# A change to a kernel

A Trainium2 kernel in raw Bass. Each change is traced through the code before it is run; then its result is given, and at the end why.

## The inputs

From the reference program:

~~~python
kernel_name = 'mk_seq_preln_d2_jaxref_r8_551a5b'
~~~

The reference program's inputs, by name, type and shape:

~~~text
L0_attn_x: float32 [4, 512, 128]
L0_attn_norm_m_w: float32 [128]
L0_attn_in_proj_w: float32 [512, 128]
L0_attn_conv_w: float32 [256, 1, 4]
L0_attn_conv_b: float32 [256]
L0_attn_x_proj_w: float32 [33, 256]
L0_attn_dt_w: float32 [256, 1]
L0_attn_dt_b: float32 [256]
L0_attn_A_log: float32 [256, 16]
L0_attn_D_skip: float32 [256]
L0_attn_out_proj_w: float32 [128, 256]
L0_attn_norm_attn_w: float32 [128]
L0_attn_q_w: float32 [128, 128]
L0_attn_k_w: float32 [64, 128]
L0_attn_v_w: float32 [64, 128]
L0_attn_o_w: float32 [128, 128]
L0_attn_norm_ffn_w: float32 [128]
L0_attn_gate_w: float32 [341, 128]
L0_attn_up_w: float32 [341, 128]
L0_attn_down_w: float32 [128, 341]
L0_ffn_W_fc: float32 [512, 128]
L0_ffn_ln_w: float32 [512]
L0_ffn_ln_b: float32 [512]
L0_ffn_W_proj: float32 [128, 512]
L1_attn_W_in: float32 [128, 512]
L1_attn_conv_w: float32 [4, 1, 256]
L1_attn_conv_b: float32 [256]
L1_attn_W_x: float32 [256, 96]
L1_attn_W_dt: float32 [64, 256]
L1_attn_b_dt: float32 [256]
L1_attn_A_log: float32 [256, 16]
L1_attn_D: float32 [256]
L1_attn_W_out: float32 [256, 128]
L1_ffn_router_w: float32 [128, 8]
L1_ffn_router_b: float32 [8]
L1_ffn_w1: float32 [8, 128, 1024]
L1_ffn_w2: float32 [8, 512, 128]
~~~

## The kernel

This version passes the check below. Parts that the changes do not touch are left out, as marked.

~~~python
from contextlib import ExitStack
import concourse.bass as bass
from concourse import mybir
P = 128
F32 = mybir.dt.float32
BF16 = mybir.dt.bfloat16
ALU = mybir.AluOpType
ACT = mybir.ActivationFunctionType
AX = mybir.AxisListType
LN_EPS = 1e-5
RMS_EPS = 1e-6
QUANT_EPS = 1e-6
# ... lines 13 to 16 left out
YLAG = 3
PER = {}
SETUP_DONE = []
def build(nc, d, sorted_rows, out):
    SEQS, D, T = d["xT"].shape
    TAPS = d["m0_cw"].shape[2]
    STATE = d["m0_Alog"].shape[2]
    HALVES = d["m0_Alog"].shape[0]
# ... lines 25 to 28 left out
    E = d["w1"].shape[0]
    MOE_H = d["w2"].shape[1]
    MB = MOE_H // P
    QB = T // P
    HD = D // N_HEADS
    SCALE = float(HD) ** -0.5
    BCR = 2 * STATE
    G = SEQS * QB
# ... lines 37 to 39 left out
    DTR = {0: 1, 1: d["m1_dtT"].shape[0]}
    assert D == P and T == 512 and HALVES == 2
    with ExitStack() as ctx:
        def sb(name, shape, dt=F32):
            return ctx.enter_context(nc.sbuf_tensor(name, shape, dt))
        bank = ctx.enter_context(nc.psum_tensor("bank", [P, 8, T], F32))
        sems = {}
# ... lines 47 to 58 left out
        pick = sb("pick", [3 * BCR, BCR, P], BF16)
        eminus = sb("eminus", [P, E])
        token_id = sb("token_id", [P, G])
        earlier = sb("earlier", [P, P])
# ... lines 63 to 69 left out
        M = []
        for m in range(2):
            M.append(dict(
                win=sb(f"m{m}_win_s", [P, 2 * HALVES * P]), cw=sb(f"m{m}_cw_s", [P, HALVES, TAPS]),
                cb=sb(f"m{m}_cb_s", [P, HALVES]),
                wx=sb(f"m{m}_wx_s", [P, HALVES, DTR[m] + BCR]), wdt=sb(f"m{m}_wdt_s", [DTR[m], HALVES * P]),
                db=sb(f"m{m}_db_s", [P, HALVES]), A=sb(f"m{m}_A_s", [P, HALVES, STATE]),
# ... lines 77 to 84 left out
        wgate = sb("wgate", [P, FFN_H])
        wup = sb("wup", [P, FFN_H])
        wdown = sb("wdown", [P, FB, D])
        fc = sb("fc", [P, MH * P])
        proj = sb("proj", [P, MH, D])
        lnw = sb("lnw", [P, MH])
        lnb = sb("lnb", [P, MH])
        projw = sb("projw", [P, MH, D])
        projb = sb("projb", [P, 1])
        router = sb("router", [P, E])
        router_b = sb("router_b", [P, E])
        w1 = sb("w1", [P, E, 2 * MOE_H])
        w2 = sb("w2", [P, E, MB, D])
        xin = sb("xin", [P, T])
# ... lines 99 to 109 stand in the diff
        yd = du
        dbu = sb("dbu", [P, 2, HALVES, T])
        hst = sb("hst", [P, HBUF, HALVES, T])
# ... lines 113 to 118 stand in the diff
        rstd_d = sb("rstd_d", [P, T])
        qs = sb("qs", [P, T])
        ks = sb("ks", [P, T])
        vs = sb("vs", [P, QB, D])
        nmax = sb("nmax", [P, N_HEADS * QB])
        psums = sb("psums", [P, QB, N_HEADS])
        rsums = sb("rsums", [P, QB, N_HEADS])
        attT = qs
        h1 = sb("h1", [P, T])
        gs = sb("gs", [P, 4, T])
        gc = sb("gc", [P, 4, T])
        prob, probT = gs, gc
        x1 = sb("x1", [P, T])
        att = x1[:].rearrange("p (j n) -> p j n", j=QB)
        x2 = sb("x2", [P, T])
        x3 = sb("x3", [P, SEQS, T])
# ... lines 135 to 153 left out
        upto = in_gc(E, G)
        place = in_gc(E, G)
        starts = in_gc(E, G)
        tiles_of = sb("tiles_of", [P, E])
        tiles_upto = sb("tiles_upto", [P, E])
        tiles_before = sb("tiles_before", [P, E])
        row_f = sb("row_f", [P, G])
        row_of = sb("row_of", [P, G], mybir.dt.uint32)
        past = in_gc(NT, E)
        expert_f = sb("expert_f", [P, NT])
        expert_of = sb("expert_of", [P, NT], mybir.dt.int32)
        target = sb("target", [P, 2], mybir.dt.uint32)
        trows = hc[:].rearrange("p a h t -> p (a h t)")[:, 0:G * ROW].rearrange("p (g w) -> p g w", w=ROW)
        srows = hc[:].rearrange("p a h t -> p (a h t)")[:, 0:NT * ROW].rearrange("p (g w) -> p g w", w=ROW)
# ... lines 168 to 174 stand in the diff
        MBANK, DBANK = 0, 6
        TILES = N_HEADS * QB
        for name, per in (
                ("first_loaded", 0), ("early_loaded", 0), ("late_loaded", 0), ("w_loaded", 0), ("setup_dve", 0), ("setup_act", 0), ("setup_pe", 0),
                ("x_loaded", 16), ("even_stored", 16), ("odd_stored", 16), ("xkeep", 1),
                ("ln_centered", 1), ("ln_squared", 1), ("ln_var", 1), ("ln_logged", 1), ("ln_rstd", 1), ("ln_done", 1),
                ("rms_squared", 1), ("rms_var", 1), ("rms_logged", 1), ("rms_rstd", 1), ("rms_done", 1),
                ("dn_squared", 1), ("dn_var", 1), ("dn_logged", 1), ("dn_rstd", 1), ("dn_done", 1), ("dn_centered", 1),
                ("raw", 2), ("tap", TAPS * HALVES), ("z", 2), ("xs", 2), ("zs", 2), ("proj", 1), ("dtrows", 1),
                ("hi", 1), ("rest", 1), ("mid", 1), ("midcopy", 1), ("lo", 1), ("dtp", 2),
                ("spabs", 2), ("spmax", 2), ("spexp", 1), ("spln", 1), ("delta", 1), ("du", 1),
                ("bbc", STATE), ("cbc", STATE), ("dA", 2 * STATE), ("ccopy", STATE),
                ("dbu", STATE), ("scan", 2 * STATE), ("hc", STATE), ("yacc", STATE),
                ("yd", 2), ("yg", 2), ("out", 1), ("res", 1),
# ... lines 189 to 191 left out
                ("attT", 1), ("o_mm", 1), ("h1", 1),
# ... lines 193 to 195 left out
                ("x2", 1),
("router_mm", 1), ("router_c", 1), ("xrow_mm", SEQS), ("xrow", SEQS), ("logit_mm", 1), ("stats", G),
                ("meanvar", G), ("mlog", 1), ("rstd", 1), ("lscaled", 1), ("lbiased", 1), ("lmax", 1), ("lsub", 1),
                ("lexp", 1), ("lsum", 1), ("eqm", 1), ("cand", 1), ("first", 1), ("onehot", 1), ("count_mm", 1),
                ("route", 0), ("rows_made", 0), ("row_of", 1), ("experts", 1), ("scattered", 16), ("blanked", 16),
                ("srows_first", 16), ("srows_rest", 16),
                ("nrow", 1), ("xT_mm", 1), ("xT", 1), ("ea_mm", 1), ("eg_mm", 1), ("es", 1), ("ey", 1),
                ("eyT_mm", 1), ("eyT", 1), ("down_e", 1), ("target", 1), ("orow", 1)):
            PER[name] = per
            sems[name] = ctx.enter_context(nc.semaphore(name))
        def nth(i, name, k=1):
            return i * PER[name] + k
        STORED = ("even_stored", "odd_stored")
        FIRST_TILES = 4
# ... lines 210 to 215 stand in the diff
            return t[:, k, :] if isinstance(k, int) else t[:, bass.ds(k, 1), :].rearrange("p o t -> p (o t)")
        first = [(dst[:], d[key]) for dst, key in ((center, "center"), (mean_d, "mean_d"), (norm_m, "norm_m"))]
        def weights_of(m):
            return [(M[m]["win"][:], d[f"m{m}_win"]), (M[m]["cw"][:], d[f"m{m}_cw"]),
                    (M[m]["cb"][:], d[f"m{m}_cb"]),
                    (M[m]["A"][:], d[f"m{m}_Alog"].rearrange("h p n -> p h n")),
                    (M[m]["wx"][:], d[f"m{m}_wx"].rearrange("(h p) n -> p h n", p=P)),
                    (M[m]["wdt"][:], d[f"m{m}_dtT"]),
                    (M[m]["db"][:], d[f"m{m}_db"]),
                    (M[m]["dskip"][:], d[f"m{m}_D"]),
                    (M[m]["wo"][:], d[f"m{m}_wo"].rearrange("(h p) n -> p h n", p=P))]
        early = weights_of(0) + [(pick[:], d["pick"]), (ident[:], d["ident"])]
        late = weights_of(1)
        late += [(dst[:], d[key]) for dst, key in (
            (mean_h, "mean_h"), (causal, "causal"), (ident16, "ident16"), (eminus, "eminus"), (token_id, "token_id"),
            (earlier, "earlier"), (new_expert, "new_expert"), (tile_starts, "tile_starts"), (tile_id, "tile_id"),
# ... lines 232 to 242 left out
        def _(sp):
# ... lines 244 to 258 left out
            with sp.Fori(2, SEQS) as k:
# ... lines 260 to 266 left out
        def _(pool):
# ... lines 268 to 271 left out
            def mamba(c, side):
                for step in range(HEAD):
                    side(step)
                for n in range(STATE):
                    side(HEAD + n)
                    pool.wait_ge(sems["scan"], nth(c, "scan", 2 * n + 2))
# ... lines 278 to 280 left out
                    pool.tensor_tensor(hc[:, n % 4], hst[:, n % HBUF],
                                       csb[:, n % CBUF:n % CBUF + 1, :].to_broadcast([P, HALVES, T]),
# ... lines 283 to 286 left out
            with pool.Fori(1, SEQS - 1) as k:
                mamba(2 * k, lambda step: None)
                mamba(2 * k + 1, lambda step: ff_side(k, step))
            mamba(2 * SEQS - 2, lambda step: None)
            ff_side(SEQS - 1, 7)
            mamba(2 * SEQS - 1, lambda step: None)
# ... lines 293 to 305 left out
        def _(act):
            def exp_A_log(m):
                act.activation(M[m]["A"][:], M[m]["A"][:], ACT.Exp).then_inc(sems["setup_act"], 1)
            act.preload_act_table_set(EXP_LN)
            act.wait_ge(sems["setup_dve"], 1)
            def inverse_root(norm, i, var_bank, eps, tile):
                act.wait_ge(sems[norm + "_var"], nth(i, norm + "_var"))
                act.activation(tile[:], bank[:, var_bank, :], ACT.Ln, bias=eps[:]).then_inc(sems[norm + "_logged"], 1)
                act.wait_ge(sems[norm + "_logged"], nth(i, norm + "_logged"))
                act.activation(tile[:], tile[:], ACT.Exp, scale=-0.5).then_inc(sems[norm + "_rstd"], 1)
            def head_square(c, centered=0):
                act.wait_ge(sems["ln_centered"], nth(c, "ln_centered"))
                act.activation(rstd_m[:], bank[:, centered, :], ACT.Square).then_inc(sems["ln_squared"], 1)
            def head_norm(c, m, k):
                inverse_root("ln", c, 1, eps_ln, rstd_m)
                if m == 0:
# ... lines 322 to 339 stand in the diff
                    if follower and follower[1] == 0:
                        if step == 3:
                            head_square(follower[0], 4)
                        if step == 4:
                            inverse_root("ln", follower[0], 5, eps_ln, rstd_m)
                        if step == 5:
                            act.wait_ge(sems["ln_done"], nth(follower[0], "ln_done"))
                            act.activation(rstd_m[:], xl_of(follower[0])[:], ACT.Square) \
                                .then_inc(sems["rms_squared"], 1)
                        if step == 6:
                            inverse_root("rms", follower[2], 5, eps_rms, rstd_m)
                w = M[m]
                bc0 = 0 if m == 0 else DTR[1]
                dt0 = BCR if m == 0 else 0
# ... lines 354 to 356 left out
                act.activation(parts[0:BCR, :], bank[bc0:bc0 + BCR, 0, :], ACT.Copy).then_inc(sems["hi"], 1)
                side(0)
                act.wait_ge(sems["mid"], nth(c, "mid"))
                act.activation(parts[BCR:2 * BCR, :], mid[:], ACT.Copy).then_inc(sems["midcopy"], 1)
# ... lines 361 to 372 left out
                act.wait_ge(sems["delta"], nth(c, "delta"))
                act.wait_ge(sems["spmax"], nth(c, "spmax", 2))
                for n in range(STATE):
                    act.wait_ge(sems["cbc"], nth(c, "cbc", n + 1))
                    if n >= CBUF:
                        act.wait_ge(sems["hc"], nth(c, "hc", n - CBUF + 1))
                    act.activation(csb[:, n % CBUF], bank[:, 1, :], ACT.Copy).then_inc(sems["ccopy"], 1)
                    for h in range(HALVES):
                        if n >= 1:
                            act.wait_ge(sems["scan"], nth(c, "scan", 2 * n - 1 + h))
                        act.activation(bank[:, 2 + h, :], delta[:, h], ACT.Exp,
                                       scale=w["A"][:, h, n:n + 1]).then_inc(sems["dA"], 1)
                    if follower and follower[1] == 1 and n == STATE - 1:
                        head_square(follower[0])
                    norm_ahead(HEAD + n)
                    side(HEAD + n)
# ... lines 389 to 395 stand in the diff
                if step == 0:
                    act.wait_ge(sems["res"], nth(side_res(k), "res"))
                    act.activation(rstd_d[:], h0[:], ACT.Square).then_inc(sems["dn_squared"], 1)
                    if not (isinstance(k, int) and k == 0):
                        keep_x()
                    inverse_root("dn", 4 * k, DBANK + 1, eps_rms, rstd_d)
                if step == 1:
                    act.wait_ge(sems["q_mm"], nth(k, "q_mm"))
                    act.activation(qs[:], bank[:, DBANK, :], ACT.Copy, scale=SCALE).then_inc(sems["q_copy"], 1)
                if step == 2:
                    act.wait_ge(sems["v_mm"], nth(k, "v_mm"))
                    act.activation(vs[:], bank[:, DBANK, :].rearrange("p (j n) -> p j n", j=QB), ACT.Copy) \
                        .then_inc(sems["v_copy"], 1)
# ... lines 409 to 435 left out
            def ff_side(k, step):
                if step == 0:
                    act.wait_ge(sems["h1"], nth(k, "h1"))
                    act.activation(rstd_d[:], h1[:], ACT.Square).then_inc(sems["dn_squared"], 1)
                    inverse_root("dn", 4 * k + 1, DBANK + 1, eps_rms, rstd_d)
                if step == 1:
                    for j, rows in enumerate(FFN_ROWS):
                        act.wait_ge(sems["gate_mm"], nth(k, "gate_mm", j + 1))
                        act.activation(gs[0:rows, j], bank[0:rows, DBANK + j % 2, :], ACT.Silu) \
# ... lines 445 to 456 left out
                if step in (16, 17):
                    for j in range(MH // 2 * (step - 16), MH // 2 * (step - 15)):
                        act.wait_ge(sems["gcen"], nth(k, "gcen", j + 1))
                        act.activation(gs[:, j], gc[:, j], ACT.Square).then_inc(sems["gsq"], 1)
                if step == 19:
                    inverse_root("dn", 4 * k + 3, DBANK + 1, eps_ln, rstd_d)
            def side_res(k):
                return 0 if isinstance(k, int) and k == 0 else 2 * k - 1
            def beside_attention(k, follower):
                mamba(2 * k, 1, lambda step: attention_side(k, step), follower)
            def beside_ff(k):
                mamba(2 * k + 1, 0, lambda step: ff_side(k, step), (2 * k + 2, 1, k))
            head_square(0)
# ... lines 470 to 476 stand in the diff
            exp_A_log(1)
            mamba(1, 0, lambda step: attention_side(0, step))
            for step in range(SIDE_STEPS):
# ... lines 480 to 486 stand in the diff
            beside_attention(SEQS - 1, None)
            for step in range(SIDE_STEPS):
# ... lines 489 to 495 stand in the diff
            act.activation(router_c[:], bank[:, 4, 0:E], ACT.Copy).then_inc(sems["router_c"], 1)
            act.wait_ge(sems["res"], nth(2 * SEQS - 1, "res"))
            for b in range(SEQS):
                act.wait_ge(sems["xrow_mm"], nth(0, "xrow_mm", b + 1))
                act.activation(trows[:, QB * b:QB * b + QB, 0:D], bank[:, b, :].rearrange("p (j n) -> p j n", n=D),
                               ACT.Copy).then_inc(sems["xrow"], 1)
            act.wait_ge(sems["meanvar"], nth(0, "meanvar", G))
            act.activation(trows[:, :, RSTD], meanvar[:, :, 1], ACT.Ln, bias=eps_ln[:]).then_inc(sems["mlog"], 1)
            act.wait_ge(sems["mlog"], 1)
            act.activation(trows[:, :, RSTD], trows[:, :, RSTD], ACT.Exp, scale=-0.5).then_inc(sems["rstd"], 1)
            act.wait_ge(sems["lsub"], 1)
            act.activation(le[:], lg[:], ACT.Exp).then_inc(sems["lexp"], 1)
            def turned(i, s):
                act.wait_ge(sems["xT_mm"], nth(i, "xT_mm"))
                act.activation(xT[:, s], bank[:, 0, 0:P], ACT.Copy).then_inc(sems["xT"], 1)
            def silu_of(i, s, reused):
                act.wait_ge(sems["ea_mm"], nth(i, "ea_mm"))
                if reused:
                    act.wait_ge(sems["ey"], nth(i - 2, "ey"))
                act.activation(es[:, s], bank[:, 1 + s, :], ACT.Silu).then_inc(sems["es"], 1)
            def hidden_turned(i, s, reused):
# ... lines 517 to 519 left out
                act.activation(eyT[:, s], bank[:, 5, :], ACT.Copy).then_inc(sems["eyT"], 1)
# ... lines 521 to 538 left out
        def _(dve):
# ... lines 540 to 542 left out
            dve.memset(one_col[:], 1.0).then_inc(sems["setup_dve"], 1)
            def convolve(c, m):
                for k in reversed(range(TAPS)):
                    back = TAPS - 1 - k
                    for h in range(HALVES):
                        weight = M[m]["cw"][:, h, k:k + 1]
# ... lines 549 to 556 left out
            def minus_A(m):
                dve.wait_ge(sems["setup_act"], m + 1)
                dve.tensor_scalar(M[m]["A"][:], M[m]["A"][:], -1.0, None, ALU.mult)
            def ternary_weights():
# ... lines 561 to 563 left out
                    ins.then_inc(sems["setup_dve"], 1)
                    last[0] += 1
                    dve.wait_ge(sems["setup_dve"], last[0])
# ... lines 567 to 569 left out
                dve.wait_ge(sems["setup_pe"], 1)
# ... lines 571 to 573 left out
                for i, v in enumerate((fcv, prv)):
                    step_done(dve.tensor_scalar(qtmp, v, thr[:, i:i + 1], None, ALU.is_gt))
                    step_done(dve.tensor_scalar(qtmp2, v, thr[:, 2 + i:3 + i], None, ALU.is_lt))
                    step_done(dve.tensor_tensor(v, qtmp, qtmp2, ALU.subtract))
                for j in range(MH):
                    step_done(dve.tensor_scalar(projw[:, j, :], proj[:, j, :], lnw[:, j:j + 1], None, ALU.mult))
                SETUP_DONE.append(last[0])
            def head_ln(c, m, centered=0):
                dve.wait_ge(sems["ln_rstd"], nth(c, "ln_rstd"))
                dve.tensor_tensor(xl_of(c)[:] if m == 0 else xn[1][:], bank[:, centered, :], rstd_m[:], ALU.mult) \
                    .then_inc(sems["ln_done"], 1)
            def head_rms(c, m, k):
                if m == 0:
                    dve.wait_ge(sems["rms_rstd"], nth(k, "rms_rstd"))
                    dve.scalar_tensor_tensor(xn[0][:], xl_of(c)[:], norm_m[:], rstd_m[:], ALU.mult, ALU.mult) \
                        .then_inc(sems["rms_done"], 1)
            def mamba(c, m, k, side, follower=None):
                def norm_ahead(step):
# ... lines 592 to 608 stand in the diff
                    dve.tensor_scalar(sp_max[:, h], bank[:, 2 + h, :], w["db"][:, h:h + 1], 0.0, ALU.add, ALU.max) \
                        .then_inc(sems["spmax"], 1)
                side(1)
                dve.wait_ge(sems["spmax"], nth(c, "spmax", 2))
                dve.wait_ge(sems["spln"], nth(c, "spln"))
                dve.tensor_tensor(delta[:], sp_max, sp_abs, ALU.add).then_inc(sems["delta"], 1)
                dve.wait_ge(sems["delta"], nth(c, "delta"))
                dve.tensor_tensor(du[:], delta[:], xs[:], ALU.mult).then_inc(sems["du"], 1)
                dve.wait_ge(sems["du"], nth(c, "du"))
                def input_of(n):
                    dve.wait_ge(sems["bbc"], nth(c, "bbc", n + 1))
                    dve.tensor_tensor(dbu[:, n % 2], du[:], bank[:, 0:1, :].to_broadcast([P, HALVES, T]),
                                      ALU.mult).then_inc(sems["dbu"], 1)
                input_of(0)
                for step in range(2, HEAD):
                    norm_ahead(step)
                    side(step)
                for n in range(STATE):
                    norm_ahead(HEAD + n)
                    side(HEAD + n)
                    if n + 1 < STATE:
                        if n >= 1:
                            dve.wait_ge(sems["scan"], nth(c, "scan", 2 * n))
                        input_of(n + 1)
                    dve.wait_ge(sems["dbu"], nth(c, "dbu", n + 1))
                    if n >= HBUF:
                        dve.wait_ge(sems["hc"], nth(c, "hc", n - HBUF + 1))
                    for h in range(HALVES):
# ... lines 637 to 642 stand in the diff
                    convolve(*follower[:2])
                dve.wait_ge(sems["yacc"], nth(c, "yacc", STATE))
                for h in range(HALVES):
                    dve.scalar_tensor_tensor(yd[:, h], xs[:, h], w["dskip"][:, h:h + 1], bank[:, 4 + h, :],
                                             ALU.mult, ALU.add).then_inc(sems["yd"], 1)
                for h in range(HALVES):
                    dve.wait_ge(sems["yd"], nth(c, "yd", h + 1))
                    dve.tensor_tensor(yd[:, h], yd[:, h], zs[:, h], ALU.mult).then_inc(sems["yg"], 1)
                dve.wait_ge(sems["out"], nth(c, "out"))
                dst, res = (h0[:], xl_of(c)[:]) if m == 0 else (seq(x3, k), x2[:])
                dve.tensor_tensor(dst, bank[:, 1, :], res, ALU.add).then_inc(sems["res"], 1)
            def attention_side(k, step):
                if step == 0:
                    dve.wait_ge(sems["dn_rstd"], nth(4 * k, "dn_rstd"))
# ... lines 657 to 667 left out
                if step == SIDE_STEPS - 1:
# ... lines 669 to 676 left out
                    dve.tensor_tensor(h1[:], bank[:, DBANK + 1, :], h0[:], ALU.add).then_inc(sems["h1"], 1)
            def ff_side(k, step):
                if step == 0:
                    dve.wait_ge(sems["dn_rstd"], nth(4 * k + 1, "dn_rstd"))
                    dve.scalar_tensor_tensor(nrm[:], h1[:], norm_f[:], rstd_d[:], ALU.mult, ALU.mult) \
# ... lines 682 to 688 left out
                if step == 7:
                    dve.wait_ge(sems["down_mm"], nth(k, "down_mm"))
                    dve.tensor_tensor(nrm[:], bank[:, DBANK, :], h1[:], ALU.add).then_inc(sems["ffn_res"], 1)
# ... lines 692 to 694 left out
                if step in (15, 16):
                    dve.wait_ge(sems["gmean"], nth(k, "gmean"))
                    for j in range(MH // 2 * (step - 15), MH // 2 * (step - 14)):
                        dve.tensor_tensor(gc[:, j], gs[:, j], bank[:, DBANK, :], ALU.subtract) \
                            .then_inc(sems["gcen"], 1)
                if step == 20:
                    dve.wait_ge(sems["pj_mm"], nth(k, "pj_mm"))
                    dve.wait_ge(sems["dn_rstd"], nth(4 * k + 3, "dn_rstd"))
                    dve.tensor_tensor(h1[:], bank[:, DBANK, :], rstd_d[:], ALU.mult).then_inc(sems["pj_scaled"], 1)
                if step == 21:
                    dve.wait_ge(sems["pj_scaled"], nth(k, "pj_scaled"))
                    dve.scalar_tensor_tensor(x2[:], h1[:], projb[:], x1[:], ALU.add, ALU.add) \
# ... lines 707 to 713 left out
            head_rms(0, 0, 0)
# ... lines 715 to 720 left out
            dve.wait_ge(sems["setup_pe"], 2)
            dve.tensor_copy(projb[:], bank[:, DBANK, 2:3]).then_inc(sems["setup_dve"], 1)
            dve.wait_ge(sems["setup_dve"], SETUP_DONE[0] + 1)
# ... lines 724 to 727 left out
            with dve.Fori(1, SEQS - 1) as k:
                beside_attention(k, (2 * k + 1, 0, k + 1))
                beside_ff(k)
            beside_attention(SEQS - 1, None)
            for step in range(SIDE_STEPS):
                ff_side(SEQS - 1, step)
            head_ln(2 * SEQS - 1, 1)
            convolve(2 * SEQS - 1, 1)
            mamba(2 * SEQS - 1, 1, SEQS - 1, lambda step: None)
# ... lines 737 to 757 left out
            dve.tensor_tensor(lg[:], lg[:], lmax[:].unsqueeze(2).to_broadcast([P, G, E]),
                              ALU.subtract).then_inc(sems["lsub"], 1)
# ... lines 760 to 781 left out
            dve.tensor_tensor(place[:], upto[:], totals, ALU.subtract).then_inc(sems["rows_made"], 1)
# ... lines 783 to 790 left out
            routed(dve.tensor_tensor(tiles_before[:], tiles_upto[:], tiles_of[:], ALU.subtract))
# ... lines 792 to 801 left out
            def normalized(i, s, reused, index):
                if reused:
                    dve.wait_ge(sems["xT_mm"], nth(i - 2, "xT_mm"))
                dve.tensor_scalar(nrow[:, s], index(0, D), index(MEAN, MEAN + 1), index(RSTD, RSTD + 1),
                                  ALU.subtract, ALU.mult).then_inc(sems["nrow"], 1)
            def gated(i, s, reused):
                dve.wait_ge(sems["es"], nth(i, "es"))
# ... lines 809 to 811 left out
                dve.tensor_tensor(ey[:, s], es[:, s], bank[:, 3 + s, :], ALU.mult).then_inc(sems["ey"], 1)
            def finished(i, s, pair, index):
                if not (isinstance(pair, int) and pair == 0):
# ... lines 815 to 820 left out
            def of_tile(i):
                if isinstance(i, int):
# ... lines 823 to 833 left out
                normalized(i + 2, i - 2, True, of_tile(i + 2))
                finished(i - 2, i - 2, 0, of_tile(i - 2))
            with dve.Fori(2, NT // 2 - 1) as pair:
                for s in range(2):
                    gated(2 * pair + s, s, True)
                    normalized(2 * pair + s + 2, s, True, of_tile(2 * pair + s + 2))
                    finished(2 * pair + s - 2, s, pair - 1, of_tile(2 * pair + s - 2))
            for i in range(NT - 2, NT + 2):
                if i < NT:
                    gated(i, i % 2, True)
                finished(i - 2, i % 2, (i - 2) // 2, of_tile(i - 2))
        @block.tensor
        def _(pe):
            def mm(dst, lhsT, rhs, start=True, stop=True):
                return pe.matmul(dst, lhsT, rhs, start=start, stop=stop)
            def sum_magnitudes():
                pe.wait_ge(sems["setup_dve"], 3)
                mm(bank[:, DBANK, 0:2], ones[:], absr[:]).then_inc(sems["setup_pe"], 1)
            def project_bias():
                pe.wait_ge(sems["setup_dve"], SETUP_DONE[0])
                for j in range(MH):
                    last = mm(bank[:, DBANK, 2:3], proj[:, j, :], lnb[:, j:j + 1], j == 0, j == MH - 1)
                last.then_inc(sems["setup_pe"], 1)
                pe.wait_ge(sems["setup_dve"], SETUP_DONE[0] + 1)
            def variance(norm, i, dst_bank, tile):
                pe.wait_ge(sems[norm + "_squared"], nth(i, norm + "_squared"))
                mm(bank[:, dst_bank, :], mean_d[:], tile[:]).then_inc(sems[norm + "_var"], 1)
            def head_center(c, m, k, centered=0):
                if m == 0:
                    pe.wait_ge(sems["x_loaded"], nth(k, "x_loaded", 16))
                else:
                    pe.wait_ge(sems["x2"], nth(k, "x2"))
                mm(bank[:, centered, :], center[:], (xin if m == 0 else x2)[:]).then_inc(sems["ln_centered"], 1)
            def head_input(c, m, k, halves=tuple(range(HALVES))):
                if m == 0:
                    pe.wait_ge(sems["rms_done"], nth(k, "rms_done"))
                else:
# ... lines 871 to 892 stand in the diff
                    last = mm(bank[0:rows, 0, :], w["wx"][:, h, :], xs[:, h], h == 0, h == HALVES - 1)
                last.then_inc(sems["proj"], 1)
                side(0)
                late_side(0)
                pe.wait_ge(sems["dtrows"], nth(c, "dtrows"))
                for h in range(HALVES):
                    mm(bank[:, 2 + h, :], w["wdt"][:, P * h:P * h + P], dt_rows[0:DTR[m], :]) \
                        .then_inc(sems["dtp"], 1)
                side(1)
                late_side(1)
                pe.wait_ge(sems["hi"], nth(c, "hi"))
                pe.wait_ge(sems["midcopy"], nth(c, "midcopy"))
                pe.wait_ge(sems["lo"], nth(c, "lo"))
                def spread(n):
                    if n >= 1:
                        pe.wait_ge(sems["dbu"], nth(c, "dbu", n))
                    mm(bank[:, 0, :], pick[:, n, :], parts[:]).then_inc(sems["bbc"], 1)
                    if n >= 1:
                        pe.wait_ge(sems["ccopy"], nth(c, "ccopy", n))
                    mm(bank[:, 1, :], pick[:, STATE + n, :], parts[:]).then_inc(sems["cbc"], 1)
                def accumulate(n):
                    pe.wait_ge(sems["hc"], nth(c, "hc", n + 1))
                    if n == 0 and follower and follower[1] == 0:
                        pe.wait_ge(sems["rms_done"], nth(follower[2], "rms_done"))
                    for h in range(HALVES):
                        last = mm(bank[:, 4 + h, :], ident[:], hc[:, n % 4, h], n == 0, n == STATE - 1)
                    last.then_inc(sems["yacc"], 1)
# ... lines 920 to 924 left out
                spread(1)
                for n in range(STATE):
                    norm_ahead(HEAD + n)
                    if follower and follower[1] == 1 and n == STATE - 1:
                        pe.wait_ge(sems["dbu"], nth(c, "dbu", STATE))
                        head_center(*follower)
                    side(HEAD + n)
                    late_side(HEAD + n)
                    if n + 2 < STATE:
                        spread(n + 2)
                    if n >= YLAG:
                        accumulate(n - YLAG)
                    behind(HEAD + n)
# ... lines 938 to 957 stand in the diff
                if step == 1:
                    pe.wait_ge(sems["dn_done"], nth(3 * k, "dn_done"))
                    mm(bank[:, DBANK, :], wq[:], nrm[:]).then_inc(sems["q_mm"], 1)
                    mm(bank[:, DBANK + 1, :], wk[:], nrm[:]).then_inc(sems["k_mm"], 1)
                if step == 2:
                    pe.wait_ge(sems["q_copy"], nth(k, "q_copy"))
                    for j in range(QB):
                        last = mm(bank[:, DBANK, P * j:P * j + P], nrm[:, P * j:P * j + P], wv[:])
                    last.then_inc(sems["v_mm"], 1)
                    pe.wait_ge(sems["k_copy"], nth(k, "k_copy"))
                i = step - TILE0 - 2
                if 0 <= i < TILES:
                    h, j = i // QB, i % QB
                    pe.wait_ge(sems["probT"], nth(k, "probT", i + 1))
                    for t in range(j + 1):
                        last = mm(bank[:, DBANK + i % 2, 0:HD], probT[:, i % 2, P * t:P * t + P],
                                  vs[:, t, HD * h:HD * h + HD], t == 0, t == j)
                    last.then_inc(sems["pv"], 1)
            def attention_late(k, step):
# ... lines 977 to 984 left out
                if 0 <= i < TILES:
# ... lines 986 to 991 left out
                    mm(bank[:, DBANK + i % 2, 0:P * (j + 1)], qs[hd, P * j:P * j + P], ks[hd, 0:P * (j + 1)],
                       True, False)
                    mm(bank[:, DBANK + i % 2, P * j:P * j + P], ident16[:], causal[:], False, True) \
                        .then_inc(sems["score"], 1)
                if step == SIDE_STEPS - 1:
# ... lines 997 to 1001 left out
                    mm(bank[:, DBANK + 1, :], wo[:], attT[:]).then_inc(sems["o_mm"], 1)
            def ff_side(k, step):
                if step == 0:
                    variance("dn", 3 * k + 1, DBANK + 1, rstd_d)
                if step == 1:
                    pe.wait_ge(sems["dn_done"], nth(3 * k, "dn_done", 2))
                    for j, rows in enumerate(FFN_ROWS):
                        if j >= 2:
                            pe.wait_ge(sems["gs"], nth(k, "gs", j - 1))
                        mm(bank[0:rows, DBANK + j % 2, :], wgate[:, P * j:P * j + rows], nrm[:]) \
                            .then_inc(sems["gate_mm"], 1)
                if step == 6:
                    for j, rows in enumerate(FFN_ROWS):
# ... lines 1015 to 1018 left out
                        mm(bank[0:rows, DBANK + (j + 1) % 2, :], wup[:, P * j:P * j + rows], nrm[:]) \
                            .then_inc(sems["up_mm"], 1)
                if step == 8:
                    pe.wait_ge(sems["x1"], nth(k, "x1"))
                    mm(bank[:, DBANK, :], center[:], x1[:]).then_inc(sems["dn_centered"], 1)
                if step == 9:
                    variance("dn", 3 * k + 2, DBANK + 1, rstd_d)
                if step == 11:
                    pe.wait_ge(sems["dn_done"], nth(3 * k, "dn_done", 3))
                    for j in range(2):
                        mm(bank[:, DBANK + j, :], fc[:, P * j:P * j + P], nrm[:]).then_inc(sems["fc_mm"], 1)
                if step == 12:
                    for j in range(2, MH):
                        pe.wait_ge(sems["gelu"], nth(k, "gelu", j - 1))
                        mm(bank[:, DBANK + j % 2, :], fc[:, P * j:P * j + P], nrm[:]).then_inc(sems["fc_mm"], 1)
            def ff_behind(k, step):
                if step == 6:
                    for j, rows in enumerate(FFN_ROWS):
                        pe.wait_ge(sems["gu"], nth(k, "gu", max(j + 1, 2)))
                        last = mm(bank[:, DBANK, :], wdown[0:rows, j, :], gc[0:rows, j], j == 0, j == FB - 1)
# ... lines 1039 to 1041 left out
                if step in (13, 14):
                    for j in range(MH // 2 * (step - 13), MH // 2 * (step - 12)):
                        last = mm(bank[:, DBANK, :], mean_h[:], gs[:, j], j == 0, j == MH - 1)
                    if step == 14:
                        last.then_inc(sems["gmean"], 1)
                if step in (16, 17):
                    for j in range(MH // 2 * (step - 16), MH // 2 * (step - 15)):
                        pe.wait_ge(sems["gsq"], nth(k, "gsq", j + 1))
                        last = mm(bank[:, DBANK + 1, :], mean_h[:], gs[:, j], j == 0, j == MH - 1)
                    if step == 17:
                        last.then_inc(sems["dn_var"], 1)
                if step == 18:
                    for j in range(MH):
                        last = mm(bank[:, DBANK, :], projw[:, j, :], gc[:, j], j == 0, j == MH - 1)
                    last.then_inc(sems["pj_mm"], 1)
            def nothing(step):
                pass
            def beside_attention(k, follower):
                mamba(2 * k, 1, k - 1, lambda step: attention_side(k, step), lambda step: attention_late(k, step),
                      nothing, follower)
            def beside_ff(k):
                mamba(2 * k + 1, 0, k + 1, lambda step: ff_side(k, step), nothing, lambda step: ff_behind(k, step),
                      (2 * k + 2, 1, k))
            pe.wait_ge(sems["first_loaded"], 16 * len(first))
            head_center(0, 0, 0)
            variance("ln", 0, 1, rstd_m)
# ... lines 1068 to 1074 stand in the diff
            mamba(1, 0, 1, lambda step: attention_side(0, step), lambda step: attention_late(0, step), nothing)
            project_bias()
            for step in range(SIDE_STEPS):
                ff_side(0, step)
                ff_behind(0, step)
# ... lines 1080 to 1086 stand in the diff
            beside_attention(SEQS - 1, None)
            for step in range(SIDE_STEPS):
                ff_side(SEQS - 1, step)
                ff_behind(SEQS - 1, step)
            pe.wait_ge(sems["res"], nth(2 * SEQS - 2, "res"))
# ... lines 1092 to 1098 stand in the diff
            for b in range(SEQS):
                for j in range(QB):
                    last = pe.transpose(bank[:, b, P * j:P * j + P], x3[:, b, P * j:P * j + P], ident[:])
                last.then_inc(sems["xrow_mm"], 1)
            pe.wait_ge(sems["router_c"], 1)
            for g in range(G):
                last = mm(bank[:, 4, E * g:E * g + E], x3[:, g // QB, P * (g % QB):P * (g % QB) + P], router_c[:])
            last.then_inc(sems["logit_mm"], 1)
            pe.wait_ge(sems["onehot"], 1)
            mm(bank[:, 5, 0:E * G], earlier[:], onehot[:].rearrange("p e g -> p (e g)"))
            mm(bank[:, 6, 0:E * G], ones[:], onehot[:].rearrange("p e g -> p (e g)")).then_inc(sems["count_mm"], 1)
            def turn(i, s):
                pe.wait_ge(sems["nrow"], nth(i, "nrow"))
                pe.transpose(bank[:, 0, 0:P], nrow[:, s], ident[:]).then_inc(sems["xT_mm"], 1)
            def expert(i):
                return nc.values_load(expert_of[0:1, i:i + 1] if isinstance(i, int) else expert_of[0:1, bass.ds(i, 1)],
                                      engines=[mybir.EngineType.PE], min_val=0, max_val=E - 1,
                                      skip_runtime_bounds_check_because="clamped to the last expert on the chip")
            def up(i, s, reused):
# ... lines 1118 to 1120 left out
                if reused:
                    pe.wait_ge(sems["es"], nth(i - 2, "es"))
                mm(bank[:, 1 + s, :], xT[:, s], of_expert[:, 0:MOE_H]).then_inc(sems["ea_mm"], 1)
                if reused:
                    pe.wait_ge(sems["ey"], nth(i - 2, "ey"))
                mm(bank[:, 3 + s, :], xT[:, s], of_expert[:, MOE_H:]).then_inc(sems["eg_mm"], 1)
            def turn_hidden(i, s):
                pe.wait_ge(sems["ey"], nth(i, "ey"))
                if not (isinstance(i, int) and i == 0):
                    pe.wait_ge(sems["eyT"], nth(i - 1, "eyT"))
                for j in range(MB):
                    last = pe.transpose(bank[:, 5, P * j:P * j + P], ey[:, s, P * j:P * j + P], ident[:])
                last.then_inc(sems["eyT_mm"], 1)
            def down(i, s, reused):
                e = expert(i)
                of_expert = w2[:, bass.ds(e, 1), :, :].rearrange("p o j n -> p (o j) n")
                pe.wait_ge(sems["eyT"], nth(i, "eyT"))
                if reused:
                    pe.wait_ge(sems["orow"], nth(i - 2, "orow"))
                for j in range(MB):
                    last = mm(bank[:, 6 + s, 0:D], eyT[:, s, P * j:P * j + P], of_expert[:, j, :], j == 0, j == MB - 1)
# ... lines 1142 to 1167 left out
def kernel(**a):
# ... lines 1169 to 1174 left out
    SEQS, T, D = x.shape
# ... lines 1176 to 1178 left out
    STATE, E, QB, BCR = 16, 8, T // 128, 32
    xp = a["L0_attn_x_proj_w"]
    eye = np.eye(128, dtype=f32)
    pick = np.zeros((3 * BCR, BCR, 128), f32)
    for part in range(3):
        for n in range(BCR):
            pick[part * BCR + n, n, :] = 1
    TOKENS = SEQS * T
# ... lines 1187 to 1193 left out
    put = {
# ... lines 1195 to 1209 left out
        "m0_db": half_cols(a["L0_attn_dt_b"]), "m0_Alog": a["L0_attn_A_log"].reshape(2, 128, STATE),
# ... lines 1211 to 1213 left out
        "m1_db": half_cols(a["L1_attn_b_dt"]), "m1_Alog": a["L1_attn_A_log"].reshape(2, 128, STATE),
# ... lines 1215 to 1235 left out
    return r.results[0]["out_rows"][0:TOKENS].reshape(SEQS, T, D)
~~~

## The check

Each version is built for the chip and then run in the instruction-level simulator with its race detector on. The run must end, and the outputs must be finite and agree with the reference within bounds. A version can fail by a data race, a semaphore race, a deadlock, NaN or inf, wrong values, a read of memory that it has not written, or a refusal by the build. The simulator fills memory that was never written with NaN and refuses most reads of bytes that still belong to an earlier tile.

## Change 1, to the kernel above

~~~diff
--- before.py
+++ after.py
@@ -99,11 +99,10 @@
         xl = sb("xl", [P, T])
         xn = [sb(f"xn{m}", [P, T]) for m in range(2)]
         rstd_m = sb("rstd_m", [P, T])
-        xs = sb("xs", [P, HALVES, T])
-        zs = sb("zs", [P, HALVES, T])
+        xs_sets = [sb(f"xs{i}", [P, HALVES, T]) for i in range(2)]
+        zs_sets = [sb(f"zs{i}", [P, HALVES, T]) for i in range(2)]
         dt_rows = sb("dt_rows", [DTR[1], T])
         parts = sb("parts", [3 * BCR, T], BF16)
-        rest = sb("rest", [BCR, T])
         mid = sb("mid", [BCR, T], BF16)
         delta = sb("delta", [P, HALVES, T])
         du = sb("du", [P, HALVES, T])
@@ -113,6 +112,7 @@
         sp_abs, sp_max = hst[:, 0], hst[:, 1]
         hc = sb("hc", [P, 4, HALVES, T])
         csb = sb("csb", [P, CBUF, T])
+        rest = csb[0:BCR, 0, :]
         xkeep = sb("xkeep", [P, T])
         h0 = sb("h0", [P, T])
         nrm = sb("nrm", [P, T])
@@ -168,7 +168,7 @@
         nrow = gs[:, 0, 0:2 * D].rearrange("p (s n) -> p s n", s=2)
         xT = gs[:, 1, 0:2 * P].rearrange("p (s n) -> p s n", s=2)
         orow = gs[:, 2, 0:2 * D].rearrange("p (s n) -> p s n", s=2)
-        es, ey, eyT = delta, du, xs
+        es, ey, eyT = delta, du, xs_sets[0]
         absr = sb("absr", [P, 2])
         thr = sb("thr", [P, 4])
         qtmp, qtmp2 = gs[:, 0], gs[:, 1]
@@ -210,6 +210,8 @@
         HEAD = 6
         SIDE_STEPS = HEAD + STATE
         TILE0 = 3
+        def set_of(c, m):
+            return c % 2 if isinstance(c, int) else 1 - m
         def xl_of(c):
             return x2 if isinstance(c, int) and c == 1 else xl
         def seq(t, k):
@@ -322,18 +324,15 @@
                     act.wait_ge(sems["ln_done"], nth(c, "ln_done"))
                     act.activation(rstd_m[:], xl_of(c)[:], ACT.Square).then_inc(sems["rms_squared"], 1)
                     inverse_root("rms", k, 1, eps_rms, rstd_m)
-            def head_silu(c, m, follows):
+            def head_silu(c, m):
+                xs, zs = xs_sets[set_of(c, m)], zs_sets[set_of(c, m)]
                 for h in range(HALVES):
                     act.wait_ge(sems["tap"], nth(c, "tap", HALVES * (TAPS - 1) + h + 1))
-                    if follows and h == 0:
-                        act.wait_ge(sems["yd"], nth(c - 1, "yd", HALVES))
                     act.activation(xs[:, h], dbu[:, 0, h], ACT.Silu, bias=M[m]["cb"][:, h:h + 1]) \
                         .then_inc(sems["xs"], 1)
                 for h in range(HALVES):
                     act.wait_ge(sems["z"], nth(c, "z", h + 1))
-                    if follows and h == 0:
-                        act.wait_ge(sems["yg"], nth(c - 1, "yg", HALVES))
-                    act.activation(zs[:, h], bank[:, 4 + h, :], ACT.Silu).then_inc(sems["zs"], 1)
+                    act.activation(zs[:, h], bank[:, DBANK + h, :], ACT.Silu).then_inc(sems["zs"], 1)
                 act.preload_act_table_set(EXP_LN)
             def mamba(c, m, side, follower=None):
                 def norm_ahead(step):
@@ -389,7 +388,7 @@
                 if follower:
                     if follower[1] == 1:
                         head_norm(*follower)
-                    head_silu(follower[0], follower[1], True)
+                    head_silu(follower[0], follower[1])
             def keep_x():
                 act.activation(xkeep[:], xin[:], ACT.Copy).then_inc(sems["xkeep"], 1)
             def attention_side(k, step):
@@ -470,7 +469,7 @@
             head_norm(0, 0, 0)
             act.wait_ge(sems["early_loaded"], 16 * len(early))
             exp_A_log(0)
-            head_silu(0, 0, False)
+            head_silu(0, 0)
             keep_x()
             mamba(0, 0, lambda step: None, (1, 0, 1))
             act.wait_ge(sems["late_loaded"], 16 * len(late))
@@ -480,7 +479,7 @@
                 ff_side(0, step)
             head_square(2)
             head_norm(2, 1, 0)
-            head_silu(2, 1, True)
+            head_silu(2, 1)
             with act.Fori(1, SEQS - 1) as k:
                 beside_attention(k, (2 * k + 1, 0, k + 1))
                 beside_ff(k)
@@ -489,7 +488,7 @@
                 ff_side(SEQS - 1, step)
             head_square(2 * SEQS - 1)
             head_norm(2 * SEQS - 1, 1, SEQS - 1)
-            head_silu(2 * SEQS - 1, 1, True)
+            head_silu(2 * SEQS - 1, 1)
             mamba(2 * SEQS - 1, 1, lambda step: None)
             act.preload_act_table_set(EXP_LN)
             act.wait_ge(sems["router_mm"], 1)
@@ -592,17 +591,16 @@
                     if follower and follower[1] == 0:
                         if step == 4:
                             head_ln(follower[0], 0, 4)
-                        if step == 6:
-                            head_rms(*follower)
                 w = M[m]
+                xs, zs = xs_sets[set_of(c, m)], zs_sets[set_of(c, m)]
                 bc0 = 0 if m == 0 else DTR[1]
                 dve.wait_ge(sems["hi"], nth(c, "hi"))
-                dve.tensor_tensor(rest[:], bank[bc0:bc0 + BCR, 0, :], parts[0:BCR, :], ALU.subtract) \
+                dve.tensor_tensor(rest, bank[bc0:bc0 + BCR, 0, :], parts[0:BCR, :], ALU.subtract) \
                     .then_inc(sems["rest"], 1)
                 dve.wait_ge(sems["rest"], nth(c, "rest"))
-                dve.tensor_copy(mid[:], rest[:]).then_inc(sems["mid"], 1)
+                dve.tensor_copy(mid[:], rest).then_inc(sems["mid"], 1)
                 dve.wait_ge(sems["mid"], nth(c, "mid"))
-                dve.tensor_tensor(parts[2 * BCR:3 * BCR, :], rest[:], mid[:], ALU.subtract).then_inc(sems["lo"], 1)
+                dve.tensor_tensor(parts[2 * BCR:3 * BCR, :], rest, mid[:], ALU.subtract).then_inc(sems["lo"], 1)
                 side(0)
                 for h in range(HALVES):
                     dve.wait_ge(sems["spabs"], nth(c, "spabs", h + 1))
@@ -637,6 +635,8 @@
                         dve.wait_ge(sems["dA"], nth(c, "dA", 2 * n + h + 1))
                         dve.tensor_tensor_scan(hst[:, n % HBUF, h], bank[:, 2 + h, :], dbu[:, n % 2, h],
                                                0.0, ALU.mult, ALU.add).then_inc(sems["scan"], 1)
+                    if n == 0 and follower and follower[1] == 0:
+                        head_rms(*follower)
                 if follower:
                     if follower[1] == 1:
                         head_ln(*follower[:2])
@@ -871,22 +871,23 @@
                     pe.wait_ge(sems["ln_done"], nth(c, "ln_done"))
                 for h in halves:
                     mm(bank[:, 2 + h, :], M[m]["win"][:, P * h:P * h + P], xn[m][:]).then_inc(sems["raw"], 1)
-            def head_gate(c, m, follows):
-                if follows:
-                    pe.wait_ge(sems["yd"], nth(c - 1, "yd", HALVES))
+            def head_gate(c, m, k):
+                if m == 0 and not (isinstance(c, int) and c <= 1):
+                    pe.wait_ge(sems["h1"], nth(k - 1, "h1"))
                 for h in range(HALVES):
-                    mm(bank[:, 4 + h, :], M[m]["win"][:, P * (HALVES + h):P * (HALVES + h + 1)], xn[m][:]).then_inc(sems["z"], 1)
+                    mm(bank[:, DBANK + h, :], M[m]["win"][:, P * (HALVES + h):P * (HALVES + h + 1)], xn[m][:]) \
+                        .then_inc(sems["z"], 1)
             def mamba(c, m, k, side, late_side, behind, follower=None):
                 def norm_ahead(step):
                     if follower and follower[1] == 0:
                         if step == 3:
-                            pe.wait_ge(sems["zs"], nth(c, "zs", HALVES))
                             head_center(*follower, 4)
                         if step == 4:
                             variance("ln", follower[0], 5, rstd_m)
                         if step == 6:
                             variance("rms", follower[2], 5, rstd_m)
                 w = M[m]
+                xs = xs_sets[set_of(c, m)]
                 rows = DTR[m] + BCR
                 for h in range(HALVES):
                     pe.wait_ge(sems["xs"], nth(c, "xs", h + 1))
@@ -938,20 +939,22 @@
                 pe.wait_ge(sems["ccopy"], nth(c, "ccopy", STATE))
                 if follower and follower[1] == 1:
                     variance("ln", follower[0], 1, rstd_m)
-                for h in range(YLAG):
-                    if follower and follower[1] == 1 and h == YLAG - 1:
+                for i in range(YLAG):
+                    if i < YLAG - 1 or not follower:
+                        accumulate(STATE - YLAG + i)
+                    if follower and follower[1] == 0 and i < HALVES:
+                        pe.wait_ge(sems["scan"], nth(c, "scan", 2 * STATE - 1 + i))
+                        head_input(*follower, (i,))
+                    if follower and follower[1] == 1 and i == 0:
                         pe.wait_ge(sems["scan"], nth(c, "scan", 2 * STATE))
                         head_input(*follower)
-                    accumulate(STATE - YLAG + h)
-                    if follower and follower[1] == 0 and h < HALVES:
-                        pe.wait_ge(sems["scan"], nth(c, "scan", 2 * STATE - 1 + h))
-                        head_input(*follower, (h,))
+                if follower:
+                    head_gate(*follower)
+                    accumulate(STATE - 1)
                 for h in range(HALVES):
                     pe.wait_ge(sems["yg"], nth(c, "yg", h + 1))
                     last = mm(bank[:, 1, :], w["wo"][:, h, :], yd[:, h], h == 0, h == HALVES - 1)
                 last.then_inc(sems["out"], 1)
-                if follower:
-                    head_gate(*follower[:2], True)
             def attention_side(k, step):
                 if step == 0:
                     variance("dn", 3 * k, DBANK + 1, rstd_d)
@@ -1068,7 +1071,7 @@
             variance("rms", 0, 1, rstd_m)
             pe.wait_ge(sems["early_loaded"], 16 * len(early))
             head_input(0, 0, 0)
-            head_gate(0, 0, False)
+            head_gate(0, 0, 0)
             mamba(0, 0, 0, nothing, nothing, nothing, (1, 0, 1))
             sum_magnitudes()
             pe.wait_ge(sems["late_loaded"], 16 * len(late))
@@ -1080,7 +1083,7 @@
             head_center(2, 1, 0)
             variance("ln", 2, 1, rstd_m)
             head_input(2, 1, 0)
-            head_gate(2, 1, True)
+            head_gate(2, 1, 0)
             with pe.Fori(1, SEQS - 1) as k:
                 beside_attention(k, (2 * k + 1, 0, k + 1))
                 beside_ff(k)
@@ -1092,7 +1095,7 @@
             head_center(2 * SEQS - 1, 1, SEQS - 1)
             variance("ln", 2 * SEQS - 1, 1, rstd_m)
             head_input(2 * SEQS - 1, 1, SEQS - 1)
-            head_gate(2 * SEQS - 1, 1, True)
+            head_gate(2 * SEQS - 1, 1, SEQS - 1)
             mamba(2 * SEQS - 1, 1, SEQS - 1, nothing, nothing, nothing)
             pe.wait_ge(sems["res"], nth(2 * SEQS - 1, "res"))
             mm(bank[:, 4, 0:E], center[:], router[:]).then_inc(sems["router_mm"], 1)
~~~

### Trace

1. The diff in order.
 - Allocation: `xs`/`zs` become two sets each, `rest` becomes `csb[0:BCR, 0, :]`, and `eyT` becomes `xs_sets[0]`.
 - Helper: `set_of(c, m)` is new.
 - ACT: `head_silu` loses its `yd` and `yg` waits and reads z from banks 6 and 7.
 - DVE: `head_rms` of an m=0 follower moves from the start of n=0 to after scan 0. `rest` is passed as an AP.
 - PE: `head_gate` writes banks 6 and 7, loses its `yd` wait and gains an `h1` wait. `norm_ahead` step 3 loses its `zs` wait.
 - PE tail: `head_input`, `head_gate` and the last accumulates are reordered.
 - Call sites follow the new signatures.

2. Set index. c=0 gives 0, c=1 gives 1 and c=2 gives 0. In the loop, 2k with m=1 gives 1-1=0, and 2k+1 with m=0 gives 1. The last, 2*SEQS-1 with m=1, is an int and gives 1. Writer (`head_silu`) and readers (PE `wx`, DVE `du` and `yd`) use the same function, so parity matches on every trip.

3. Does `head_silu(c+1)` overwrite a set still being read? That set belonged to c-1. ACT has passed its `delta` wait for c, and DVE issues that `delta` after `yg` of c-1, with the `out` wait between. PE's reads for c-1 precede its `proj`. The removed waits are not needed for xs and zs.

4. Did those waits protect something else? `sp_abs` is `hst[:, 0]`, read by Pool for c. The `sp` values for c+1 come from `dtp`. PE issues `dtp` after the `out` matmul of c, which waited for `yg`, hence `yacc` 16 and `hc` 16. `parts` is rewritten only after the `proj` matmul, which is later on PE than all spreads. Closed.

5. `rest` in csb slot 0. DVE writes it after `hi` of c. DVE had waited for `yacc` 16 of c-1, so Pool had finished its csb reads. Its last reader increments `lo`. PE waits `lo` before the spreads, and ACT writes csb slot 0 only after `cbc` 1. The shape is [32, 512] F32 starting at partition 0, the same as before. The lifetime is closed at both ends.

6. Moved `head_rms`. At n=0 ACT does ccopy 1 and dA 1 and 2, then `norm_ahead(6)` waits `rms_var`. PE issues that after `spread(1)`, which needs `dbu` 1 and `ccopy` 1, both already given. DVE does `input_of(1)`, scans 1 and 2, then waits `rms_rstd`. PE needs `rms_done` only at `accumulate(0)`, reached at n=3. No cycle forms. Bank 5 is still guarded by that wait, and `rstd_m` is next written no earlier than n=15 of the next mamba.

7. Removed `zs` wait at step 3. Bank 4's last reader is now `yd` of c-1. PE waited for `yg` of c-1 before its `out` matmul, so `head_center(..., 4)` is ordered.

8. PE tail, STATE=16, YLAG=3. The loop accumulates 0 to 12.
 - m=0 follower: accumulate 13, wait scan 31, input half 0; accumulate 14, wait scan 32, half 1; gate; accumulate 15.
 - m=1 follower: accumulate 13, wait scan 32, `head_input`; accumulate 14; gate; accumulate 15.
 - No follower: 13, 14, 15.
 Each state is added once and the last carries stop. `yacc` reaches 16.

9. Can the early `head_input` deadlock? It waits `ln_done` from DVE `head_ln` after the scans, which needs `ln_rstd` from ACT after its loop, which needs `ln_var`, issued earlier on PE. Pool's hc 15 reuses the slot of 11, already accumulated. DVE waits `yacc` 16 only after convolve, which needs `raw` alone. No cycle appears.

10. Gate into banks 6 and 7, m=0 follower of `beside_attention(k)`. The follower's third value is k+1, so the wait is `h1` of k. DVE produces that at step 21, inside n=15, reading bank 7 after `o_mm`, which PE issued in `attention_late` before its tail. Earlier bank 6 results feed `attT`, which `o_mm` needs. Ordered, and the wait can be met. For c=1 no side work has used these banks.

11. m=1 gates. `head_input` precedes them and depends on `x2` of k. `x2` follows `pj_scaled` and the last `dn_rstd`, the final readers of banks 6 and 7. The peeled gates for 2 and 2*SEQS-1 have the same chain.

12. Who keeps the next side from overwriting z before ACT reads it? Side step 0 writes bank 7 after `dn_squared`. ACT issues that square after both zs activations, and the Trainium skill's PSUM page says ScalarE's queue is strict FIFO. Bank 6 is then written after `dn_done`, further down that chain. The gate for c=1 over z of c=0 follows `hi` of 0, behind zs of 0 on ACT.

13. One write of bank 6 is not a side step: `sum_magnitudes` after `mamba(0)`, `mm(bank[:, DBANK, 0:2], ...)`, waiting only `setup_dve` 3. z of c=1, half 0, now lies there. Is ACT's read ordered before it? DVE must reach its magnitude steps after `mamba(0)`, since `setup_pe` 1 comes from PE only then. Nothing in DVE's `mamba(0)` waits for zs of 1. `minus_A(1)`, though, waits `setup_act` 2, given by `exp_A_log(1)`, which ACT runs after `head_silu(1, 0)`. If `minus_A(1)` precedes `ternary_weights()`, the write is ordered; otherwise ACT's read and PE's write of bank 6 could meet. Lines 715 to 720 decide this and are left out.

14. z in bank 6 for c=1 is complete before `sum_magnitudes` on PE, so only the ACT read is at stake. `project_bias` writes bank 6 after `mamba(1)` and the attention work that follows zs of 1, so it is ordered.

15. Space and final reuse. Growth is 2*4096 - 2048 = 6144 bytes per partition. The total cannot be formed, because HBUF, CBUF and many buffers are left out. `eyT` in `xs_sets[0]` was last read for c=2*SEQS-2, well before the expert phase. Bank 6 is next used by routing and bank 7 by the expert phase, after all mambas.

16. Weighing. No printed line shows a certain failure. The open risks are bank 6 at `sum_magnitudes`, which would be a data race, and the space. The riskiest new access is the gate write to banks 6 and 7, closed by the `h1` wait before it and by `dn_squared` behind zs after it. The forecast is a pass, with a data race as the main alternative.

Verdict before the run: it passes the check (chance of passing: 66 in 100).

### Result

The version failed with a data race.

~~~text
PsumBankConflict: PSUM bank conflict (core 0): PE WRITE(bank) and the earlier Activation READ(bank) both use PSUM bank 6, partitions 0-31, and nothing orders them: the earlier instruction is Activation instruction #76 and engine PE is only synchronized with Activation instructions through #73.
Prior Instruction I-956 : ACT Activation wait:S[z]>=3 out=[dt.float32@zs1_set:[[1024, 128], [1, 512]]] in=[dt.float32@bank_set+3072:[[4096, 128], [1, 512]], 0, 1, 0] func=ActivationFunctionType.Silu  update:S[zs]++1
Current Instruction I-4647 :  PE Matmult wait:S[setup_dve]>=3 out=[dt.float32@bank_set+3072:[[4096, 128], [1, 2]]] in=[dt.float32@absr_set:[[2, 128], [1, 2]], dt.float32@ones_set:[[128, 128], [1, 128]]] start_tensor_calc=True stop_tensor_calc=True tile_size=(128, 128) tile_position=(0, 0)  update:S[setup_pe]++1
~~~

## Trying a fix

Step 13 found it: ACT #76 is the Silu reading z of c=1, half 0, from bank 6 into `zs1`; the PE write is `sum_magnitudes`, waiting only `setup_dve` 3 and synchronized through #73. PE itself must wait for `zs` of c=1 there.

~~~diff
--- before.py
+++ after.py
@@ -849,4 +849,5 @@
             def sum_magnitudes():
                 pe.wait_ge(sems["setup_dve"], 3)
+                pe.wait_ge(sems["zs"], nth(1, "zs", HALVES))
                 mm(bank[:, DBANK, 0:2], ones[:], absr[:]).then_inc(sems["setup_pe"], 1)
             def project_bias():
~~~

`zs` reaches 4 after both Silu reads of c=1, so the write to bank 6 follows them. ACT needs only `tap` and `z` of c=1, both given inside `mamba(0)` on DVE and PE, so no cycle forms. The next `zs` increments need later PE work. No space is added. The remaining risk is a second conflict over banks 6 and 7 or in the moved tail, which this early stop hid; steps 10 to 12 speak against it. Chance of passing: 86 in 100.

The patched version passed the check.

The run confirms that waiting for `zs` 4 orders ACT's read before the matmul in `sum_magnitudes`, and that no second fault was behind it; the patched version was not run on a chip. The patch cures the fault. It asks for slightly more than needed: half 1 lies in bank 7, which that matmul does not write, so 3 would do. The wait occurs once, outside the loop, and the change stands whole. The try says that PE itself must wait. That is too strict: a wait for `zs` on DVE before it gives `setup_dve` 3 would carry the order as well (not run).

## Why change 1 failed

The deciding rule is on the Trainium skill's PSUM page: two engines must be kept apart by bank and quadrant, whatever columns they use. Before the change z of c=1 lay in banks 4 and 5, so `sum_magnitudes` found bank 6 unused and needed no wait for ACT.

A chip would be harmed if the two overlap, since that page says a collision raises an error and spoils reads. A write that came first would also replace z in columns 0 and 1 (not run).

The trace in hindsight. Step 13 named the exact pair and rightly left its order open, since lines 715 to 720 are left out: if `minus_A(1)` stood before `ternary_weights()`, it would carry the order through `setup_act` 2. The message settles it: PE is synchronized with ACT only through #73, so no such chain covers the read. Step 16 listed the pair as an open risk and still forecast a pass. It also called the gate write to banks 6 and 7 closed by the `h1` wait before it and by `dn_squared` behind zs after it. For c=1 neither holds: `head_gate` skips the `h1` wait, and `sum_magnitudes()` writes bank 6 before PE reaches any side step that waits for `dn_squared`.

The printed lines of PE gave no order: its sequence is `head_gate` for c=1, `accumulate(STATE - 1)`, the `out` matmul, then `sum_magnitudes()`, and no wait there names `zs`, `xs` or `setup_act`.

The recounted figures hold: sets 0, 1, 0 for c = 0, 1, 2; accumulates 13, 14, 15; growth 6144 bytes. The second named risk, space, did not occur: the failing version ran in the simulator, and the patched version has the same buffers.

To carry over. When a change moves a result into a PSUM bank that other code uses, list every other access to that bank in the same quadrants, one-time setup code included. For each pair on different engines, find what orders the two: one wait, or a chain of waits and queue order. A pair for which the printed lines show no order is unproven and should weigh heavily in the forecast.
